# A change to a kernel

A Trainium2 kernel in raw Bass. Each change is traced through the code before it is run; then its result is given, and at the end why.

## The inputs

From the reference program:

~~~python
kernel_name = 'mk_cond_resid_d4_seqx_r2_8e56ab'
~~~

The reference program's inputs, by name, type and shape:

~~~text
x: float32 [2, 2048, 512]
cond_1024: float32 [2, 512]
L0_cond_W1: float32 [512, 512]
L0_cond_b1: float32 [512]
L0_cond_W2: float32 [512, 512]
L0_cond_b2: float32 [512]
L1_cond_Wx: float32 [512, 512]
L1_cond_Wh: float32 [512, 512]
L1_cond_b: float32 [512]
L2_cond_W_router: float32 [8, 1024]
L2_cond_router_bias: float32 [8]
L2_cond_s_w1: float32 [2, 1024, 512]
L2_cond_s_w3: float32 [2, 1024, 512]
L2_cond_s_w2: float32 [2, 512, 1024]
L2_cond_r_w1: float32 [8, 512, 512]
L2_cond_r_w2: float32 [8, 512, 512]
L3_cond_W: float32 [512, 1024]
L3_cond_b: float32 [512]
L3_cond_alpha: float32 [512]
~~~

## The kernel

This version passes the check below. Parts that the changes do not touch are left out, as marked.

~~~python
from contextlib import ExitStack
import numpy as np
import concourse.bass as bass
from concourse import mybir
ALU = mybir.AluOpType
ACT = mybir.ActivationFunctionType
AX = mybir.AxisListType
F32 = mybir.dt.float32
F32R = mybir.dt.float32r
F16 = mybir.dt.float16
I32 = mybir.dt.int32
P = 128
BATCH, TIME, D = 2, 2048, 512
KD = D // P
SEGS = 32
STEPS = TIME // SEGS
LANES = SEGS * BATCH
TOKENS = BATCH * TIME
CHUNK_STEPS = 4
CW = CHUNK_STEPS * LANES
CHUNKS = TOKENS // CW
TOL = 2.0 ** -19
EXPERTS = 8
GW = 512
# ... lines 25 to 29 left out
def scan_layer(nc, name, src, x_in, x_out, cond, ident, ones, warm, rough, leaky, parts, gate=None, ready=None):
    WARM, ROUGH = warm // CHUNK_STEPS, rough // CHUNK_STEPS
    PK = KD // parts
    own = [slice(h * PK, (h + 1) * PK) for h in range(parts)]
# ... lines 34 to 36 left out
    with ExitStack() as ctx:
        sb = lambda n, s, d=F32: ctx.enter_context(nc.sbuf_tensor(f"{name}_{n}", s, d))
        sems = []
        def sem(n):
            sems.append(nc.alloc_semaphore(name=f"{name}_{n}"))
            return sems[-1]
        psum = lambda n, s: ctx.enter_context(nc.psum_tensor(f"{name}_{n}", s, F32))
# ... lines 44 to 53 left out
            scale, inv_scale = sb("scale", [P, 1]), sb("inv_scale", [P, 1])
# ... lines 55 to 62 left out
        acc = [psum(f"acc{i}", [P, KD, CW]) for i in range(2)]
# ... lines 64 to 67 left out
        if gate:
# ... lines 69 to 79 left out
            inv, scl, fac = gate["inv"], gate["scl"], gate["fac"]
# ... lines 81 to 126 left out
        with nc.Block() as block:
# ... lines 128 to 182 left out
            def _(pe):
                def gate_rows(x, w):
                    for k in range(KD):
                        mm = nc.tensor.matmul(pg[0][0:BATCH, :], x[:, k, :], w[:, k, :], start=(k == 0), stop=(k == KD - 1))
                    mm.then_inc(row_mm, 1)
                def gate_turns():
                    for m in range(KD):
                        mm = nc.tensor.matmul(pg[1][:, BATCH * m:BATCH * m + BATCH], grow[:, m * P:(m + 1) * P], ident[0:BATCH, 0:BATCH], start=True, stop=True)
# ... lines 191 to 195 left out
                if gate:
# ... lines 197 to 208 left out
                    for k in range(KD):
                        mm = nc.tensor.matmul(pg[2][0:BATCH, 0:EXPERTS], cond[:, k, :], wrt[:, k, :], start=(k == 0), stop=(k == KD - 1))
# ... lines 211 to 218 left out
                def bulk(q, p, m, rough):
# ... lines 220 to 229 left out
                    cols = slice(m * P, (m + 1) * P)
                    for k in range(KD):
                        for w, x in (((wx_hi, x_hi),) if rough else ((wx_hi, x_hi), (wx_lo, x_hi), (wx_hi, x_lo))):
                            mm = nc.tensor.matmul(acc[p][:, m, :], w[:, k, cols], x[p][:, k, :],
                                                  start=(not gate and m % 2 == 0 and k == 0 and x is x_hi and w is wx_hi), stop=False, skip_group_check=True)
                    if not gate:
                        mm = nc.tensor.matmul(acc[p][:, m, :], b2[:, cols], ones16, start=False, stop=False, skip_group_check=True)
                    if m == KD - 1:
                        mm.then_inc(bulk_done, 1)
                def chunk(q, p, c, o, u, ahead):
                    rough = rough_chunk(q)
                    for j in range(CHUNK_STEPS):
# ... lines 242 to 244 left out
                        def state(ms, ks, w, h, last=False):
                            for m in range(*ms.indices(KD)):
                                for k in range(*ks.indices(KD)):
                                    mm = nc.tensor.matmul(out[m], w[:, k, m * P:(m + 1) * P], h[:, k, at:at + LANES], start=False,
# ... lines 249 to 298 left out
            def _(act):
# ... lines 300 to 335 left out
                def chunk(q, p, c, o, u, ahead):
                    for j in range(CHUNK_STEPS):
                        s = q * CHUNK_STEPS + j
                        cols = slice(j * LANES, (j + 1) * LANES)
# ... lines 340 to 380 left out
            def _(dve):
                done = [0]
                def link(ins):
                    done[0] += 1
                    ins.then_inc(w_chain, 1)
                    dve.wait_ge(w_chain, done[0])
# ... lines 387 to 471 left out
                def chunk(q, p, c, o, u, ahead):
                    for j in range(CHUNK_STEPS):
                        s = q * CHUNK_STEPS + j
                        at = 0 if is_first(c, j) else BATCH
                        cols = slice(j * LANES, (j + 1) * LANES)
# ... lines 477 to 495 left out
                        if o is not None:
                            if j == 0:
                                wait_alone(dve, stored[p], (u + 1) * 16, 16)
                            add = nc.vector.tensor_tensor(xo[p][:, :, cols], xs_chunk(c)[:, :, cols], hist[p][:, :, cols], ALU.add)
# ... lines 500 to 563 left out
HID = 16
# ... lines 565 to 570 left out
SLOT_TILES = (2 * TOKENS + EXPERTS * (P - 1)) // P
SLOTS = SLOT_TILES * P
TILES = TOKENS // P
GROUP_TILES = GW // P
NORMS_S, NORMS_R = 12, 16
PART_GROUPS = 4
ORDER = ((7, 0, 1, 2), (3, 4, 5, 6))
RETURNS = (1, 2, 0, 7)
EARLY = ((4, 8), (5, 9), (0, 10), (1, 10), (2, 11), (3, 11), (7, 12))
ROUGH_CHUNK, ROUGH_STEPS, ROUGH_AT = 2, 28, 35
# ... lines 581 to 585 left out
ROWS_RING = 4
# ... lines 587 to 590 left out
def row_ring(keep, t):
    half = t % ROWS_RING
# ... lines 593 to 621 left out
def shared_part(nc, src, part, keep, x_in, x_out, dram):
    first_part = part == 0
    arena, ident = keep["arena"], keep["ident"]
    inv, scl, fac = keep["inv"], keep["scl"], keep["fac"]
    gsel, slots = keep["gsel"], keep["slots"]
    group = ORDER[part]
    slot = lambda gl: (gl + part) % 2
    ITEMS = PART_GROUPS * HID
    hidden = (lambda i: (i + 1) % HID) if first_part else (lambda i: i)
    LOADED = HID if first_part else HID - 1
    load_tile = lambda q: hidden(q + HID - LOADED)
    with ExitStack() as ctx:
        sb = lambda n, s, d=F32: ctx.enter_context(nc.sbuf_tensor(f"sh{part}_{n}", s, d))
        sem = lambda n: ctx.enter_context(nc.semaphore(f"sh{part}_{n}"))
        psum = lambda n, s: ctx.enter_context(nc.psum_tensor(f"sh{part}_{n}", s, F32))
# ... lines 637 to 649 stand in the diff
            at[0] += 2 * words
            if dtype != F16:
                a = a.bitcast(dtype)
# ... lines 653 to 655 left out
        x_loaded = [sem("x_loaded0"), sem("x_loaded1")]
        xh_ready, xl_ready = sem("xh_ready"), sem("xl_ready")
        p1_filled, p1_free, sig_ready = sem("p1_filled"), sem("p1_free"), sem("sig_ready")
# ... lines 659 to 665 stand in the diff
            la_hi, la_lo = (scratch(KD * GW // 2, "p (k t) -> p k t", F16, k=KD) for _ in range(2))
            turned = scratch(GROUP_TILES * D, "p (j c) -> p j c", F16, j=GROUP_TILES)
            T3 = [P, TILES, EXPERTS]
# ... lines 669 to 690 left out
            at[0] = EBASE + 4 * KD * CW + 2 * KD * GW
            at_lane = [scratch(LISTED * P // 2, "p (i n) -> p i n", F16, i=LISTED) for _ in range(2)]
            in_tile = [scratch(LISTED * (SLOT_TILES + 1) // 2, "p (i n) -> p i n", F16, i=LISTED) for _ in range(2)]
            assert at[0] <= EBASE + 4 * KD * CW + 2 * KD * GW + 2 * GROUP_TILES * D
# ... lines 695 to 698 left out
            const_in, zeroed, list_ready, list_used, listed = sem("const_in"), sem("zeroed"), sem("list_ready"), sem("list_used"), sem("listed")
        else:
            xold = scratch(2 * KD * CW, "p (c k n) -> p c k n", c=2, k=KD)
# ... lines 702 to 712 stand in the diff
        CHOSEN = 13
        COUNTED = CHOSEN + 9
# ... lines 715 to 725 left out
        def split_at(j):
            last = matrix_end(order[j])
            return E_AT + j if last is None else (PART_GROUPS - 1) * HID + (last - 1) + 2
        def stage_load(q):
            if q < LOADED:
                return src["shared_w"][load_tile(q)], TILE
            q -= LOADED
# ... lines 733 to 735 left out
                return src["norms_r"][q].rearrange("p r n -> p (r n)"), MATRIX
            return src["routed_w"][order[q - NORMS_R]], MATRIX
        STAGES = LOADED + (NORMS_R + 2 * EXPERTS if first_part else 2)
# ... lines 739 to 747 stand in the diff
        tile_cols = lambda b, j: b[:, j // 2, :, (j % 2) * P:(j % 2) * P + P]
        with nc.Block() as block:
            @block.sync
            def _(sp):
# ... lines 752 to 757 left out
                    sp.dma_start(stage[q % 2][:, 0:words], what).then_inc(stage_in[q % 2], 16)
                def load_x(gl):
                    if gl >= 2:
# ... lines 761 to 768 stand in the diff
                    if a:
                        sp.wait_ge(la_lo_ready, KD * a)
                    if a == LOOKS - 1:
# ... lines 772 to 774 left out
                def turn_look(a, k):
                    if a and k == 0:
                        sp.wait_ge(xt_stored, 16 * a)
                    for half, (x, ready) in enumerate(((la_hi, la_hi_ready), (la_lo, la_lo_ready))):
                        sp.wait_ge(ready, KD * a + k + 1)
                        c = half * D + k * P
                        sp.dma_start_transpose(turned[:, :, c:c + P], x[:, k, :]).then_inc(row_turned, 16)
                def store_look(a):
                    sp.wait_ge(row_turned, 16 * 2 * KD * (a + 1))
                    sp.dma_start(dram["xt"][a * GW:(a + 1) * GW, :].rearrange("(j p) c -> p j c", p=P), turned).then_inc(xt_stored, 16)
                def load_old(gl):
                    if gl:
                        sp.wait_ge(old_out, 16 * gl)
                    sp.dma_start(xold, x_out[2 * RETURNS[gl]:2 * RETURNS[gl] + 2].rearrange("c p k n -> p c k n")).then_inc(old_in, 16)
                def finished(g):
# ... lines 790 to 792 left out
                    else:
                        sp.wait_ge(old_out, 16 * (RETURNS.index(g) + 1))
                def load_pair(v):
                    c, half = ROUGH_CHUNK + v // 2, v % 2
# ... lines 797 to 801 left out
                    sp.dma_start(scan["z"][v % 2], x_out[c][:, :, half * 2 * LANES:(half + 1) * 2 * LANES]).then_inc(z_in[v % 2], 16)
                def load_chunks(g):
                    sp.wait_ge(h_used, (PART_GROUPS - 1) * HID + (4 * (g + 1) * KD * CW - 1) // (2 * TILE) + 1)
# ... lines 805 to 811 stand in the diff
                    sp.dma_start(brow[:], src["l3_b"]).then_inc(b_in, 16)
                    sp.dma_start(decay[:], src["l3_alpha"]).then_inc(b_in, 16)
                if first_part:
# ... lines 815 to 818 left out
                for n in range(ITEMS):
                    gl, i = divmod(n, HID)
                    if n + LEAD + 1 < (LOADED if first_part else STAGES):
# ... lines 822 to 831 left out
                    if first_part:
# ... lines 833 to 838 left out
                        elif a is not None:
                            store_look(a)
                        if NORM_AT - AHEAD <= n < NORM_AT - AHEAD + NORMS_R:
                            load_stage(LOADED + n - (NORM_AT - AHEAD))
# ... lines 843 to 853 stand in the diff
                        v, second_step = divmod(n - (ROUGH_AT - 2), 2)
                        if 0 <= v < ROUGH_STEPS // 2 and not second_step:
                            load_pair(v)
                        for g, item in EARLY:
                            if n == (PART_GROUPS - 1) * HID + item:
                                load_chunks(g)
                if first_part:
                    sp.wait_ge(stored[0], 16 * (PART_GROUPS // 2))
# ... lines 862 to 865 left out
                else:
                    sp.wait_ge(old_out, 16 * PART_GROUPS)
            @block.tensor
            def _(pe):
                def first(n):
                    gl, i = divmod(n, HID)
                    if i == 0 and gl:
                        pe.wait_ge(xl_ready, KD * (gl + 1 - part))
                    if gl == 0 and n + LOADED > HID:
                        pe.wait_ge(stage_done, n + LOADED - HID + 1)
                    w0 = hidden(i) * 2 * TILE
                    for half in range(2):
                        u = 2 * n + half
                        if u >= P1:
                            pe.wait_ge(p1_free, u - P1 + 1)
                        if first_part and n == 0:
                            pe.wait_ge(lead_done, half + 1)
                        j = 0
                        for k in range(KD):
                            if first_part and u == 0:
                                pe.wait_ge(xl_ready, k + 1)
                            hi = w0 + half * PIECE + k * P
                            for w, x in ((hi, xh), (hi + TILE, xh), (hi, xl)):
                                mm = nc.tensor.matmul(p1[u % P1][:], arena[:, w:w + P], x[slot(gl)][:, :, k, :], start=(j == 0), stop=(j == 3 * KD - 1))
                                j += 1
                        mm.then_inc(p1_filled, 1)
                def second(n):
                    gl, i = divmod(n, HID)
# ... lines 894 to 896 left out
                    if i == 0 and gl:
                        pe.wait_ge(p2_free, KD * gl)
                    w0 = hidden(i) * 2 * TILE + 2 * PIECE
                    for m in range(KD):
                        hi = w0 + m * P
# ... lines 902 to 916 stand in the diff
                        pe.wait_ge(px_free, a)
                    else:
                        pe.wait_ge(wr_ready, 1)
                    for t in range(GROUP_TILES):
                        i = 0
                        for k in range(KD):
                            for x, w in ((la_hi, wr_hi), (la_hi, wr_lo), (la_lo, wr_hi)):
                                mm = nc.tensor.matmul(px[:, t * EXPERTS:(t + 1) * EXPERTS], x[:, k, t * P:(t + 1) * P], w[:, k, :],
                                                      start=(i == 0), stop=(i == 3 * KD - 1))
                                i += 1
                    mm.then_inc(px_filled, 1)
                def spread_max(links, w, turn):
                    pe.wait_ge(chain, links + 2 * turn)
                    if turn == 0:
                        mm = nc.tensor.matmul(px[0:w, 0:P], mxs[:, 0:w], ident[:], start=True, stop=True)
                    else:
                        mm = nc.tensor.matmul(px[:, P:P + w], full[0:w, :], diag[0:w, 0:w], start=True, stop=True)
                    mm.then_inc(hop, 1)
                def rough_step(s):
# ... lines 936 to 942 left out
                    for m in range(KD):
                        cols = slice(m * P, (m + 1) * P)
# ... lines 945 to 947 left out
                    for m in range(KD):
                        nc.tensor.matmul(acc[:, m, :], b2[:, m * P:(m + 1) * P], scan["ones16"][:, 0:LANES], start=False, stop=False, skip_group_check=True)
                    for m in range(KD):
                        for k in range(KD):
                            mm = nc.tensor.matmul(acc[:, m, :], scan["wr_hi"][:, k, m * P:(m + 1) * P], scan["h_hi"][:, k, BATCH:], start=False,
                                                  stop=(k == KD - 1), skip_group_check=True)
                    mm.then_inc(pre_ready, 1)
                if first_part:
                    pe.wait_ge(zeroed, 1)
                for n in range(ITEMS):
# ... lines 958 to 970 stand in the diff
                        pe.wait_ge(chain, 2)
                        nc.tensor.matmul(px[:, P:P + 1], keep["ones"][0:1, :], lk_mx[0:1, 1:2], start=True, stop=True).then_inc(hop, 1)
                    if first_part and n == ROUTE_AT + 2:
                        pe.wait_ge(chain, CHOSEN)
                        for h in range(2):
                            mm = nc.tensor.matmul(px[:, h * P:(h + 1) * P], both[:, h * 16:(h + 1) * 16, :].rearrange("p t e -> p (t e)"), full, start=True, stop=True)
                        mm.then_inc(hop, 1)
                    if first_part and n == ROUTE_AT + 4:
                        pe.wait_ge(chain, COUNTED)
                        for h in range(2):
                            nc.tensor.matmul(px[:, 0:264], counts[:, h, :], offset[:, h, :], start=(h == 0), stop=False)
                        nc.tensor.matmul(px[:, 0:256], upper, both.rearrange("p t e -> p (t e)"), start=False, stop=True).then_inc(hop, 1)
                    u = n - (ROUTE_AT + 8) - 1
                    if first_part and 0 <= u < LISTS:
                        pe.wait_ge(list_ready, u + 1)
                        for i in range(LISTED):
                            mm = nc.tensor.matmul(px[:, 0:SLOT_TILES], at_lane[u % 2][:, i, :], in_tile[u % 2][:, i, 0:SLOT_TILES],
                                                  start=(u == 0 and i == 0), stop=(u == LISTS - 1 and i == LISTED - 1))
                        mm.then_inc(list_used, 1)
                    if first_part and 1 <= n - SCALE_AT <= 2:
# ... lines 991 to 998 stand in the diff
                def split_tile(q):
                    if q >= LEAD:
# ... lines 1001 to 1003 left out
                    nc.scalar.activation(arena[:, w0:w0 + 2 * PIECE], raw[:, 0:2 * PIECE], ACT.Copy, scale=scl[:, 1:2])
                    nc.scalar.activation(arena[:, w0 + 2 * PIECE:w0 + TILE], raw[:, 2 * PIECE:TILE], ACT.Copy, scale=scl[:, 2:3]).then_inc(stage_hi, 1)
                def split_matrix(j):
                    q = LOADED + NORMS_R + j
                    act.wait_ge(stage_in[q % 2], in_stage(q))
                    if j == 0:
                        act.wait_ge(chain, ROUTED + 8)
                        act.wait_ge(xt_stored, 16 * LOOKS)
                    last = matrix_end(order[j])
                    if last is not None:
                        act.wait_ge(h_used, (PART_GROUPS - 1) * HID + last)
                    w0 = RBASE + order[j] * 2 * MATRIX
                    col = 4 + order[j] % 2
                    nc.scalar.activation(arena[:, w0:w0 + MATRIX], stage[q % 2][:], ACT.Copy, scale=scl[:, col:col + 1]).then_inc(stage_hi, 1)
# ... lines 1018 to 1047 left out
                for n in range(ITEMS):
# ... lines 1049 to 1056 left out
                    nc.scalar.copy(h_hi[n % 2][:], full_h[n % 2][:]).then_inc(hh_ready, 1)
                    if n + AHEAD < LOADED:
                        split_tile(n + AHEAD)
                    if first_part:
# ... lines 1061 to 1064 left out
                        elif a is not None:
# ... lines 1066 to 1069 left out
                    elif n == MAX_AT + 5:
                        act.wait_ge(stage_in[LOADED % 2], in_stage(LOADED))
                        act.wait_ge(chain, 6)
                        nc.scalar.activation(scan["wr_hi"][:], wr_raw, ACT.Copy, scale=lk_scale[:, 0:1]).then_inc(wr_hi_ready, 1)
# ... lines 1074 to 1085 stand in the diff
                        act.wait_ge(h_used, ITEMS - 4)
                        for k in range(KD):
                            nc.scalar.copy(scan["x_hi"][c % 2][:, k, :], scan["xs"][:, c, k, :]).then_inc(split_done, 1)
                if first_part:
                    for j in range(2 * EXPERTS):
                        if split_at(j) >= ITEMS:
# ... lines 1092 to 1095 left out
            def _(dve):
                done = [0]
                part_lead = 1 if first_part else 0
                def link(ins):
                    done[0] += 1
                    ins.then_inc(chain, 1)
                    dve.wait_ge(chain, done[0])
# ... lines 1103 to 1122 left out
                def split_x(gl, k):
                    dve.wait_ge(xh_ready, KD * (gl - part) + k + 1)
                    nc.vector.scalar_tensor_tensor(xl[slot(gl)][:, :, k, :], xres[slot(gl)][:, :, k, :], scl[:, 0:1], xh[slot(gl)][:, :, k, :],
                                                   ALU.mult, ALU.subtract).then_inc(xl_ready, 1)
# ... lines 1127 to 1132 left out
                def routed_scales(turn):
# ... lines 1134 to 1138 left out
                    elif turn == 1:
                        dve.wait_ge(hop, 3)
                        link(nc.vector.tensor_reduce(row[0:2, :], px[0:2, 0:P], AX.X, ALU.max))
                        link(nc.vector.tensor_scalar(diag[0:2, 0:2], ident[0:2, 0:2], row[0:2, 0:1], None, ALU.mult))
                    else:
                        dve.wait_ge(hop, 4)
# ... lines 1145 to 1151 stand in the diff
                def choose(turn):
                    one = (one1, one2)[turn]
                    link(nc.vector.tensor_reduce(top, sel, AX.X, ALU.max))
# ... lines 1155 to 1158 left out
                    if turn == 0:
                        link(nc.vector.scalar_tensor_tensor(sel, one1, -1e30, sel, ALU.mult, ALU.add))
# ... lines 1161 to 1188 left out
                def spots_of():
                    link(nc.vector.tensor_tensor(sel, place[:, 0:256].rearrange("p (t e) -> p t e", e=EXPERTS), every(base), ALU.add))
                    for c, one in enumerate((one1, one2)):
                        link(nc.vector.tensor_tensor(key, sel, one, ALU.mult))
                        link(nc.vector.tensor_reduce(spot_f[:, c, :], key, AX.X, ALU.add))
                    link(nc.vector.tensor_copy(slots[:], spot_f))
                def lanes_of():
                    link(nc.vector.tensor_single_scalar(part_i, slots[:], 127, ALU.bitwise_and))
                    link(nc.vector.tensor_copy(part_f, part_i))
                    link(nc.vector.tensor_tensor(whole_f, spot_f, part_f, ALU.subtract))
                def list_part(u):
                    if u >= 2:
                        dve.wait_ge(list_used, u - 1)
                    for i in range(LISTED):
                        c, t = divmod(u * LISTED + i, TILES)
# ... lines 1204 to 1216 stand in the diff
                                                   la_hi[:, k, :].rearrange("p (c n) -> p c n", c=2), ALU.mult, ALU.subtract).then_inc(la_lo_ready, 1)
                def scores(a):
                    dve.wait_ge(px_filled, a + 1)
                    nc.vector.scalar_tensor_tensor(s[:, GROUP_TILES * a:GROUP_TILES * (a + 1), :], px[:, 0:GROUP_TILES * EXPERTS].rearrange("p (t e) -> p t e", e=EXPERTS),
                                                   fac[:, 5:6], keep["lt"][:].unsqueeze(1).broadcast_to([P, GROUP_TILES, EXPERTS]), ALU.mult, ALU.add).then_inc(logits_out, 1)
# ... lines 1222 to 1228 stand in the diff
                    dve.wait_ge(h_used, HID * (gl + 1))
                    if first_part and gl == 0:
# ... lines 1231 to 1237 stand in the diff
                        dve.wait_ge(px_free, LOOKS)
                        dve.wait_ge(xt_stored, 16 * LOOKS)
                        dve.wait_ge(const_in, 32)
                        link(nc.vector.tensor_tensor(sel, s, every(bias), ALU.add))
                        choose(0)
                    elif step == 1:
                        choose(1)
                        link(nc.vector.tensor_tensor(both, one1, one2, ALU.add))
                    elif step == 2:
# ... lines 1247 to 1318 left out
                def rough_sum(s):
# ... lines 1320 to 1324 left out
                    nc.vector.tensor_tensor(scan["gz"], scan["gz"], scan["hd"][:, :, BATCH:], ALU.add).then_inc(arg_ready, 1)
# ... lines 1326 to 1329 left out
                if first_part:
# ... lines 1331 to 1335 left out
                    split_tile(1)
                    dve.wait_ge(wr_hi_ready, 1)
                    nc.vector.scalar_tensor_tensor(wr_lo[:], wrx[:], scl[:, 3:4], wr_hi[:], ALU.mult, ALU.subtract).then_inc(wr_ready, 1)
# ... lines 1339 to 1346 stand in the diff
                    dve.wait_ge(p1_filled, 2 * n + 1)
                    nc.vector.scalar_tensor_tensor(half_h[n % 2][:], sig[n % 2][:], 2.0 ** -41, p1[2 * n % P1][:], ALU.mult, ALU.mult).then_inc(p1_free, 1)
                    dve.wait_ge(p1_filled, 2 * n + 2)
                    dve.wait_ge(p1_free, 2 * n + 1)
                    nc.vector.tensor_tensor(full_h[n % 2][:], half_h[n % 2][:], p1[(2 * n + 1) % P1][:], ALU.mult).then_inc(p1_free, 1)
                    if 4 <= i < 4 + KD and gl + 1 < PART_GROUPS:
                        split_x(gl + 1, i - 4)
                    dve.wait_ge(hh_ready, n + 1)
                    nc.vector.tensor_tensor(h_lo[n % 2][:], full_h[n % 2][:], h_hi[n % 2][:], ALU.subtract).then_inc(h_ready, 1)
# ... lines 1356 to 1364 stand in the diff
                        split_tile(n + AHEAD)
                    if first_part:
# ... lines 1367 to 1370 left out
                        elif a is not None:
# ... lines 1372 to 1376 left out
                        if n == SCALE_AT:
                            dve.wait_ge(stage_done, LOADED + NORMS_R)
                        if 0 <= n - SCALE_AT <= 2:
                            routed_scales(n - SCALE_AT)
                        for j in range(2 * EXPERTS):
# ... lines 1382 to 1389 stand in the diff
                            rough_left(rough)
                        v, half = divmod(n - (ROUGH_AT - 2), 2)
                        if 0 <= v < ROUGH_STEPS // 2 and half:
                            for clip in (True, False):
                                rough_input(v, clip)
                if not first_part:
                    dve.wait_ge(h_used, ITEMS - 2)
# ... lines 1397 to 1405 left out
            def _(pool):
                if first_part:
# ... lines 1408 to 1412 left out
                    pool.wait_ge(p1_filled, 2 * (PART_GROUPS - 1) * HID)
# ... lines 1414 to 1416 left out
                else:
                    nc.gpsimd.memset(b2[:], 0.0).then_inc(b_zeroed, 1)
                    for i in range(2):
                        pool.wait_ge(keep["y_stored"][i], Y_STORED[i])
                    for number in range(8 * PART_GROUPS):
# ... lines 1422 to 1428 stand in the diff
def add_shared(nc, keep, part, slot):
    for m in range(KD):
        x = keep["xres"][slot][:, :, m, :]
        nc.vector.scalar_tensor_tensor(x, keep["p2"][m][:].rearrange("p (c n) -> p c n", c=2), keep["fac"][:, 1:2], x, ALU.mult, ALU.add
                                       ).then_inc(keep["p2_free"][part], 1)
def store_last(sp, keep, part, x_out):
    slot, c = (PART_GROUPS - 1 + part) % 2, 2 * ORDER[part][-1]
    sp.wait_ge(keep["p2_free"][part], KD * PART_GROUPS)
# ... lines 1437 to 1440 left out
def routed_part(nc, src, keep, x_in, x_out, dram):
    arena, ident16, fac = keep["arena"], keep["ident16"], keep["fac"]
# ... lines 1443 to 1447 left out
    with ExitStack() as ctx:
        sb = lambda n, s, d=F32: ctx.enter_context(nc.sbuf_tensor(f"ro_{n}", s, d))
        sem = lambda n: ctx.enter_context(nc.semaphore(f"ro_{n}"))
        psum = lambda n, s, d=F32: ctx.enter_context(nc.psum_tensor(f"ro_{n}", s, d))
# ... lines 1452 to 1456 left out
        pf, py = [psum(f"pf{i}", [P, D]) for i in range(2)], [psum(f"py{i}", [P, D]) for i in range(2)]
        rows_in = keep["rows_in"]
        stage_in, x_loaded, xh_ready, xl_ready = sem("stage_in"), sem("x_loaded"), sem("xh_ready"), sem("xl_ready")
        f_done, g_done, hh_ready, hs_ready, s_done, y_ready = (sem(n) for n in ("f_done", "g_done", "hh_ready", "hs_ready", "s_done", "y_ready"))
        xt_in, ht_in = keep["xt_in"], [sem("ht_in0"), sem("ht_in1")]
        stored = keep["y_stored"]
        with nc.Block() as block:
# ... lines 1464 to 1503 left out
            def _(pe):
                def product(out, a, e, w0):
                    i = 0
                    for k in range(KD):
                        for lhs, w in ((0, 0), (0, MATRIX), (D, 0)):
                            mm = nc.tensor.matmul(out, a[:, lhs + k * P:lhs + (k + 1) * P],
# ... lines 1510 to 1518 left out
                def second(t, e):
                    pe.wait_ge(ht_in[t % 2], 16 * (t // 2 + 1))
                    if t >= 2:
                        pe.wait_ge(y_ready, t - 1)
                    product(py[t % 2][:], ht[t % 2], e, 2 * MATRIX).then_inc(s_done, 1)
# ... lines 1524 to 1532 left out
            def _(act):
                def leave(t):
# ... lines 1535 to 1541 stand in the diff
                        act.wait_ge(hs_ready, t - 1)
                    nc.scalar.activation(h[t % 2], pf[t % 2][:], ACT.Gelu, scale=fac[:, 2:3]).then_inc(g_done, 1)
                    act.wait_ge(g_done, t + 1)
                    if t >= 2:
                        act.wait_ge(ht_in[t % 2], 16 * (t // 2))
                    nc.scalar.activation(hs[t % 2][:, 0:D], h[t % 2], ACT.Copy, scale=fac[:, 3:4]).then_inc(hh_ready, 1)
                    if t >= LAG:
                        leave(t - LAG)
                    if SPLIT_AT <= t < SPLIT_AT + KD:
                        act.wait_ge(x_loaded, 16)
                        nc.scalar.activation(xh[:, :, t - SPLIT_AT, :], xres[:, :, t - SPLIT_AT, :], ACT.Copy, scale=scl[:, 0:1]).then_inc(xh_ready, 1)
# ... lines 1553 to 1565 left out
def build(nc, src, out, x2, x3, dram):
    with ExitStack() as ctx:
        sb = lambda n, s, d=F32: ctx.enter_context(nc.sbuf_tensor(n, s, d))
        ident, ones, ident16 = sb("ident", [P, P]), sb("ones", [4, P]), sb("ident16", [P, P], F16)
        cond, lt, wrx = sb("cond", [P, KD, BATCH]), sb("lt", [P, EXPERTS]), sb("wrx", [P, KD, EXPERTS])
        sums = sb("sums", [P, NORMS_S + NORMS_R, KD])
        inv, scl, fac = sb("inv", [P, 6]), sb("scl", [P, 6]), sb("fac", [P, 6])
# ... lines 1573 to 1578 left out
        sem = lambda n: ctx.enter_context(nc.semaphore(n))
        pair = lambda n, d: [sm(f"{n}{i}", [P, 2, KD, CW], d) for i in range(2)]
        base = nc.sbuf_base
        keep = {**kept, "spent": spent, "x2_stored": x2_stored, "cond": cond, "ident": ident, "ones": ones, "arena": sm("arena", [P, ARENA], F16),
# ... lines 1583 to 1587 left out
                "p2": [ctx.enter_context(nc.psum_tensor(f"p2_{i}", [P, GW], F32)) for i in range(KD)], "p2_free": [sem(f"p2_free{i}") for i in range(2)],
# ... lines 1589 to 1622 left out
    before = each(np.less.outer(e, e).T)
# ... lines 1624 to 1659 left out
~~~

## The check

Each version is built for the chip and then run in the instruction-level simulator with its race detector on. The run must end, and the outputs must be finite and agree with the reference within bounds. A version can fail by a data race, a semaphore race, a deadlock, NaN or inf, wrong values, a read of memory that it has not written, or a refusal by the build. The simulator fills memory that was never written with NaN and refuses most reads of bytes that still belong to an earlier tile.

## Change 1, to the kernel above

~~~diff
--- before.py
+++ after.py
@@ -637,13 +637,13 @@
         stage, xres, xh, xl = (keep[n] for n in ("stage", "xres", "xh", "xl"))
         sig = [sb(f"sig{i}", [P, GW]) for i in range(2)]
         half_h = [sb(f"half_h{i}", [P, GW]) for i in range(2)]
-        full_h = [sb(f"full_h{i}", [P, GW]) for i in range(2)]
+        full_h = half_h
         h_hi = [sb(f"h_hi{i}", [P, GW], F16) for i in range(2)]
         h_lo = [sb(f"h_lo{i}", [P, GW], F16) for i in range(2)]
-        P1 = 3 if first_part else 2
+        P1 = 3
         p1 = [psum(f"p1_{i}", [P, GW]) for i in range(P1)]
         p2 = keep["p2"]
-        px = psum("px", [P, GW])
+        px = psum("px" if first_part else "acc", [P, GW])
         at = [EBASE]
         def scratch(words, dims=None, dtype=F32, **sizes):
             a = arena[:, at[0]:at[0] + 2 * words]
@@ -659,7 +659,8 @@
         hh_ready, h_ready, h_used = sem("hh_ready"), sem("h_ready"), sem("h_used")
         p2_free = keep["p2_free"][part]
         stored, STORED = keep["stored"], 0 if first_part else 16 * (PART_GROUPS // 2)
-        px_filled, px_free = sem("px_filled"), sem("px_free")
+        if first_part:
+            px_filled, px_free = sem("px_filled"), sem("px_free")
         chain, hop = sem("chain"), sem("hop")
         if first_part:
             la = scratch(2 * KD * CW, "p (c k n) -> p c k n", c=2, k=KD)
@@ -702,11 +703,13 @@
             ya, yb = [scratch(D) for _ in range(2)], [scratch(D) for _ in range(2)]
             y_in = [sem("y_in0"), sem("y_in1")]
             y_part, y_ready, old_in, old_out = sem("y_part"), sem("y_ready"), sem("old_in"), sem("old_out")
+            pair_hi, pair_ready, y_turned, y_half, y_added = (sem(n) for n in ("pair_hi", "pair_ready", "y_turned", "y_half", "y_added"))
             scan, cond = keep["scan"], keep["cond"]
             brow, b_lo, b2, decay, lk_scale, lk_mx = (keep[n] for n in ("brow", "b_lo", "b2", "decay", "lk_scale", "lk_mx"))
             wr_raw, wx_raw = (stage[q % 2][:].rearrange("p (k n) -> p k n", k=KD) for q in (LOADED, LOADED + 1))
             b_in, b_zeroed, wr_hi_ready, wx_hi_ready, b_lo_ready, split_done = (sem(n) for n in ("b_in", "b_zeroed", "wr_hi_ready", "wx_hi_ready", "b_lo_ready", "split_done"))
-            acc = psum("acc", [P, KD, LANES])
+            acc = px[:, 0:KD * LANES].rearrange("p (k n) -> p k n", k=KD)
+            pair16, turned = sb("pair16", [P, 2 * D], F16), sb("turned", [P, 2 * D], F16)
             z_in, rough_room, x16_ready = [sem("z_in0"), sem("z_in1")], sem("rough_room"), sem("x16_ready")
             pre_ready, g_ready, gz_ready, arg_ready, hi_ready, hd_ready = (
                 sem(n) for n in ("pre_ready", "g_ready", "gz_ready", "arg_ready", "hi_ready", "hd_ready"))
@@ -739,9 +742,13 @@
         in_stage = lambda q: 16 * ((q - LEAD) // 2 + 1) if q >= LEAD else 0
         MAX_AT = HID + GROUP_TILES * 2 + 1
         SCALE_STEPS = (0, 2, 4, 6, 7, 8, 9)
-        def jobs(n):
+        def returned(n):
             gl, i = divmod(n, HID)
-            return [(8 * gl + i - 1, gl, "own" if i > GROUP_TILES else "old", (i - 1) % GROUP_TILES)] if 1 <= i <= 8 else ()
+            step = 1 if gl == PART_GROUPS - 1 else 2
+            j, rest = divmod(i - 1, step)
+            if not 0 <= n < ITEMS or rest or not 0 <= j < 2 * GROUP_TILES:
+                return None
+            return 2 * GROUP_TILES * gl + j, gl, "own" if j >= GROUP_TILES else "old", j % GROUP_TILES
         def look(n):
             a, i = divmod(n - look_at(0), 3)
             return (a, i) if 0 <= a < LOOKS else (None, None)
@@ -761,8 +768,15 @@
                         sp.wait_ge(stored[slot(gl)], STORED + 16 * (gl // 2))
                     c = 2 * group[gl]
                     sp.dma_start(xres[slot(gl)][:], x_in[c:c + 2].rearrange("c p k n -> p c k n")).then_inc(x_loaded[slot(gl)], 16)
+                def turn_rows(number):
+                    if number:
+                        sp.wait_ge(y_added, number)
+                    sp.wait_ge(pair_ready, number + 1)
+                    sp.dma_start_transpose(turned[:].rearrange("p (q n) -> p q n", n=P), pair16[:]).then_inc(y_turned, 16)
                 def store_x(gl):
                     sp.wait_ge(p2_free, KD * (gl + 1))
+                    if not first_part:
+                        sp.wait_ge(y_added, 2 * GROUP_TILES * (gl + 1))
                     c = 2 * group[gl]
                     sp.dma_start(x_out[c:c + 2].rearrange("c p k n -> p c k n"), xres[slot(gl)][:]).then_inc(stored[slot(gl)], 16)
                 def load_look(a):
@@ -805,7 +819,7 @@
                     finished(g)
                     sp.dma_start(scan["xs"][:, 2 * g:2 * g + 2], x_out[2 * g:2 * g + 2].rearrange("c p k n -> p c k n")).then_inc(keep["lk_loaded"][g], 16)
                 def store_old(gl):
-                    sp.wait_ge(px_free, 8 * gl + GROUP_TILES)
+                    sp.wait_ge(y_added, 2 * GROUP_TILES * gl + GROUP_TILES)
                     sp.dma_start(x_out[2 * RETURNS[gl]:2 * RETURNS[gl] + 2].rearrange("c p k n -> p c k n"), xold).then_inc(old_out, 16)
                 if not first_part:
                     load_old(0)
@@ -843,11 +857,13 @@
                         for j in range(2 * EXPERTS):
                             if n == min(split_at(j) - 2, ITEMS - 1):
                                 load_stage(LOADED + NORMS_R + j)
-                    elif i == 6:
+                    elif i == 9:
                         store_old(gl)
                         if gl + 1 < PART_GROUPS:
                             load_old(gl + 1)
                     if not first_part:
+                        if returned(n):
+                            turn_rows(returned(n)[0])
                         if n == MAX_AT + 6:
                             sp.wait_ge(b_lo_ready, 1)
                             sp.dma_start(b2[1:2, :], b_lo[:]).then_inc(b_in, 16)
@@ -902,15 +918,6 @@
                         for j, (w, h) in enumerate(((hi, h_hi), (hi + TILE, h_hi), (hi, h_lo))):
                             mm = nc.tensor.matmul(p2[m][:], arena[:, w:w + P], h[n % 2][:], start=(i == 0 and j == 0), stop=(i == HID - 1 and j == 2))
                     mm.then_inc(h_used, 1)
-                def job(number, a, kind, j):
-                    if number:
-                        pe.wait_ge(px_free, number)
-                    if not first_part and number == 2 * 8:
-                        pe.wait_ge(chain, 3)
-                    pe.wait_ge(y_ready, number + 1)
-                    for k in range(KD):
-                        mm = nc.tensor.transpose(px[:, k * P:(k + 1) * P], yb[number % 2][:, k * P:(k + 1) * P], ident[:])
-                    mm.then_inc(px_filled, 1)
                 def logits(a):
                     pe.wait_ge(la_lo_ready, KD * (a + 1))
                     if a:
@@ -958,13 +965,9 @@
                     first(n)
                     if not first_part and 0 <= n - ROUGH_AT < ROUGH_STEPS:
                         rough_step(n - ROUGH_AT)
-                    todo = () if first_part else jobs(n)
-                    if todo:
-                        job(*todo[0])
                     if first_part and look(n)[1] == 2:
                         logits(look(n)[0])
                     if not first_part and n == MAX_AT + 2:
-                        pe.wait_ge(px_free, 16)
                         pe.wait_ge(chain, 1)
                         nc.tensor.matmul(px[0:1, 0:P], lk_mx[:, 0:1], ident[:], start=True, stop=True).then_inc(hop, 1)
                     if not first_part and n == MAX_AT + 4:
@@ -991,8 +994,6 @@
                         spread_max(ROUTED + 2, 2, n - SCALE_AT - 1)
                     if n:
                         second(n - 1)
-                    if len(todo) > 1:
-                        job(*todo[1])
                 second(ITEMS - 1)
             @block.scalar
             def _(act):
@@ -1074,12 +1075,23 @@
                     elif n == MAX_AT + 6:
                         act.wait_ge(stage_in[(LOADED + 1) % 2], in_stage(LOADED + 1))
                         nc.scalar.activation(scan["wx_hi"][:], wx_raw, ACT.Copy, scale=lk_scale[:, 0:1]).then_inc(wx_hi_ready, 1)
+                    if not first_part and returned(n):
+                        number = returned(n)[0]
+                        act.wait_ge(y_ready, number + 1)
+                        if number:
+                            act.wait_ge(y_turned, 16 * number)
+                        nc.scalar.copy(pair16[:, 0:D], yb[number % 2]).then_inc(pair_hi, 1)
                     if not first_part and 0 <= n - ROUGH_AT < ROUGH_STEPS:
                         step = n - ROUGH_AT
                         act.wait_ge(pre_ready, step + 1)
                         nc.scalar.activation(scan["gt"], acc[:], ACT.Sigmoid, scale=keep["lk_inv"][:, 0:1]).then_inc(g_ready, 1)
                         act.wait_ge(arg_ready, step + 1)
                         nc.scalar.activation(scan["h_hi"][:, :, BATCH:], scan["gz"], ACT.Tanh).then_inc(hi_ready, 1)
+                    if not first_part and returned(n + 1):
+                        number, a, kind, j = returned(n + 1)
+                        t = (group[a] if kind == "own" else RETURNS[a]) * GROUP_TILES + j
+                        act.wait_ge(y_in[number % 2], 32 * (number // 2 + 1))
+                        nc.scalar.activation(ya[number % 2], ya[number % 2], ACT.Copy, scale=gsel[:, 0, t:t + 1]).then_inc(y_part, 1)
                     if not first_part and n >= ITEMS - 2:
                         c = ROUGH_CHUNK + ROUGH_STEPS // CHUNK_STEPS + n - (ITEMS - 2)
                         act.wait_ge(keep["lk_loaded"][c // 2], 16)
@@ -1145,7 +1157,7 @@
                         scales(4, 2)
                         link(nc.vector.tensor_tensor(fac[:, 2:3], inv[:, 0:1], inv[:, 4:5], ALU.mult))
                         link(nc.vector.scalar_tensor_tensor(fac[:, 3:4], scl[:, 0:1], 2.0 ** -13, scl[:, 4:5], ALU.mult, ALU.mult))
-                        link(nc.vector.scalar_tensor_tensor(fac[:, 4:5], fac[:, 2:3], 2.0 ** 13, inv[:, 5:6], ALU.mult, ALU.mult))
+                        link(nc.vector.scalar_tensor_tensor(fac[:, 4:5], fac[:, 2:3], 2.0 ** 25, inv[:, 5:6], ALU.mult, ALU.mult))
                 if first_part:
                     wide = lambda a: a.unsqueeze(2).broadcast_to(T3)
                     every = lambda a: a.unsqueeze(1).broadcast_to(T3)
@@ -1204,13 +1216,22 @@
                         nc.vector.tensor_scalar(at_lane[u % 2][:, i, :], lanes, part_f[:, c, t:t + 1], token[:, t:t + 1], ALU.is_equal, ALU.mult)
                         one = nc.vector.tensor_scalar(in_tile[u % 2][:, i, 0:SLOT_TILES], starts, whole_f[:, c, t:t + 1], None, ALU.is_equal)
                     one.then_inc(list_ready, 1)
-                def job(number, a, kind, j):
+                def add_rows(number, a, kind, j):
                     dst = xres[slot(a)] if kind == "own" else xold
                     if kind == "old" and j == 0:
                         dve.wait_ge(old_in, 16 * (a + 1))
-                    dve.wait_ge(px_filled, number + 1)
+                    if a:
+                        dve.wait_ge(p2_free, KD * a)
+                    dve.wait_ge(y_turned, 16 * (number + 1))
                     cols = tile_cols(dst, j)
-                    nc.vector.tensor_tensor(cols, cols, px[:].rearrange("p (k n) -> p k n", k=KD), ALU.add).then_inc(px_free, 1)
+                    for half, signal in enumerate((y_half, y_added)):
+                        part_t = turned[:, half * D:(half + 1) * D].rearrange("p (k n) -> p k n", k=KD)
+                        nc.vector.scalar_tensor_tensor(cols, part_t, fac[:, 4:5], cols, ALU.mult, ALU.add).then_inc(signal, 1)
+                        if half == 0:
+                            dve.wait_ge(y_half, number + 1)
+                def low_rows(number):
+                    dve.wait_ge(pair_hi, number + 1)
+                    nc.vector.tensor_tensor(pair16[:, D:2 * D], yb[number % 2], pair16[:, 0:D], ALU.subtract).then_inc(pair_ready, 1)
                 def split_look(a, k):
                     dve.wait_ge(la_hi_ready, KD * a + k + 1)
                     nc.vector.scalar_tensor_tensor(la_lo[:, k, :].rearrange("p (c n) -> p c n", c=2), la[:, :, k, :], scl[:, 0:1],
@@ -1222,7 +1243,6 @@
                 def weigh(number, a, kind, j):
                     t = (group[a] if kind == "own" else RETURNS[a]) * GROUP_TILES + j
                     dve.wait_ge(y_in[number % 2], 32 * (number // 2 + 1))
-                    nc.vector.tensor_scalar(ya[number % 2], ya[number % 2], gsel[:, 0, t:t + 1], None, ALU.mult).then_inc(y_part, 1)
                     dve.wait_ge(y_part, number + 1)
                     nc.vector.scalar_tensor_tensor(yb[number % 2], yb[number % 2], gsel[:, 1, t:t + 1], ya[number % 2], ALU.mult, ALU.add).then_inc(y_ready, 1)
                 def leave(gl):
@@ -1231,7 +1251,7 @@
                         for s_in in keep["x2_stored"]:
                             dve.wait_ge(s_in, X2_STORED)
                     if not first_part:
-                        dve.wait_ge(px_free, 8 * (gl + 1))
+                        dve.wait_ge(y_added, 2 * GROUP_TILES * (gl + 1))
                     add_shared(nc, keep, part, slot(gl))
                 def route(step):
                     if step == 0:
@@ -1339,8 +1359,6 @@
                 else:
                     for q in range(LEAD):
                         split_tile(q)
-                if not first_part:
-                    weigh(*jobs(1)[0])
                 for n in range(ITEMS):
                     gl, i = divmod(n, HID)
                     dve.wait_ge(sig_ready, n + 1)
@@ -1356,9 +1374,10 @@
                     rough = n - ROUGH_AT if not first_part and 0 <= n - ROUGH_AT < ROUGH_STEPS else None
                     if rough is not None:
                         rough_sum(rough)
-                    if not first_part:
-                        for todo in jobs(n):
-                            job(*todo)
+                    if not first_part and returned(n):
+                        low_rows(returned(n)[0])
+                    if not first_part and returned(n - 1):
+                        add_rows(*returned(n - 1))
                     if i == 0 and gl:
                         leave(gl - 1)
                     if n + AHEAD < LOADED:
@@ -1382,8 +1401,8 @@
                             if n == split_at(j):
                                 split_matrix(j)
                     else:
-                        for ahead in (jobs(n + 1) if n + 1 < ITEMS and n else ()):
-                            weigh(*ahead)
+                        if returned(n + 1):
+                            weigh(*returned(n + 1))
                         if n - MAX_AT in SCALE_STEPS:
                             scan_scale(SCALE_STEPS.index(n - MAX_AT))
                         if rough is not None:
@@ -1422,7 +1441,7 @@
                         gl, i = divmod(number, 8)
                         t = (group[gl] if i >= GROUP_TILES else RETURNS[gl]) * GROUP_TILES + i % GROUP_TILES
                         if number >= 2:
-                            pool.wait_ge(px_filled, number - 1)
+                            pool.wait_ge(pair_ready, number - 1)
                         for c, y in enumerate((ya, yb)):
                             nc.gpsimd.indirect_dma_start(y[number % 2], None, dram["y"], bass.IndirectOffsetOnAxis(ap=slots[:, c, t:t + 1], axis=0)
                                                          ).then_inc(y_in[number % 2], 16)
@@ -1535,7 +1554,7 @@
                     act.wait_ge(s_done, t + 1)
                     if t >= 2:
                         act.wait_ge(stored[t % 2], 16 * (t // 2))
-                    nc.scalar.activation(y[t % 2], py[t % 2][:], ACT.Copy, scale=fac[:, 4:5]).then_inc(y_ready, 1)
+                    nc.scalar.activation(y[t % 2], py[t % 2][:], ACT.Copy, scale=2.0 ** -12).then_inc(y_ready, 1)
                 for t in range(SLOT_TILES):
                     act.wait_ge(f_done, t + 1)
                     if t >= 2:
~~~

### Trace

1. The diff, hunk by hunk.
   - `full_h` becomes an alias of `half_h`, `P1` is 3 in both parts, and part 1's `px` is named "acc".
   - `px_filled`/`px_free` exist only in part 0. Five semaphores and `pair16`, `turned` are new, and `acc` becomes a view of `px`.
   - `returned(n)` replaces `jobs`. SP gains `turn_rows`, and `store_x`, `store_old` wait on `y_added`, with `store_old` at i == 9.
   - PE loses `job` and its waits. ACT gains the `pair16` copy and the `ya` scaling.
   - DVE gains `low_rows` and `add_rows`. `weigh` loses its first multiply, and `leave` waits on `y_added`.
   - Pool waits on `pair_ready`. Routed `y` is scaled by 2^-12, and `fac[:, 4:5]` by 2^25.

2. Space. SBUF in part 1: two `full_h` of 2 KiB go, and `pair16` and `turned` of 2 KiB each come, net 0. PSUM: 4 banks `p2`, 3 `p1`, 1 `px`, which is 8. Before it was 4 + 2 + 1 + 1. The `acc` view covers 0:256 of 512 columns and rearranges to [P, 4, 64]. Both spaces fit.

3. Is the alias `full_h = half_h` safe? The multiply reads and writes `half_h[n % 2]` after `dve.wait_ge(p1_free, 2 * n + 1)`, so the first write has landed. ACT's copy is covered by `hh_ready` n + 1, waited before the `h_lo` subtract. The next write, at n + 2, waits `p1_filled` 2(n + 2) + 1. PE issues first(n + 2) after second(n), whose product reads `h_lo`; its waits (lines 894 to 896) are left out. DVE's own FIFO and the intervening operations also put the old read before the new write in program order, but the ordering rests on that chain through PE. No fault appears.

4. Do `px` and `acc` collide in the shared bank? PE writes `px[0:1, 0:P]` at n = 27 and `px[:, P:P + 1]` at n = 29, with `chain` 2 before the second. Rough steps begin at n = 35. `wr_hi` is made by ACT after `chain` 6, which covers the scale reads that precede it. The waits at the head of `rough_step` are left out, but its matmuls consume `wr_hi`. The removed `chain` 3 wait guarded only the deleted `job`, and no transpose now writes the bank.

5. Values of `returned`. For gl 0 to 2 the step is 2: i = 1, 3, 5, 7 are old j 0 to 3, and i = 9 to 15 are own. n = 1 gives 0, n = 15 gives 7, n = 17 gives 8, n = 47 gives 23. For gl = 3 the step is 1: n = 49 gives 24 and n = 56 gives 31. n = 0, -1 and 64 give None. All 32 numbers occur once, matching `8 * PART_GROUPS` in Pool, and the tuple for number 0 is truthy.

6. The `ya`/`yb` chain. Number 0: ACT at n = 0 waits `y_in` 32, scales `ya`, and sets `y_part` 1. DVE at n = 0 waits both and writes `yb` (`y_ready` 1). At n = 1 ACT copies the high half (`pair_hi` 1) and DVE subtracts (`pair_ready` 1). Pool's gather of number 2 waits `pair_ready` 1: `weigh(0)` is before it through `y_ready` and `pair_hi`, and the subtract is itself the increment. Each buffer is free.

7. `pair16` and `turned` reuse. ACT's copy for `number` waits `y_turned` 16·number, so the earlier DMA has read both halves, and DVE's lower half inherits that through `pair_hi`. SP's turn waits `y_added` number, set by the second half-add, which itself waited `y_half`. Only one transpose is in flight, so `y_turned` cannot be met by a mix. The Trainium skill warns that transposes on two streams corrupt each other; in part 1 the printed lines transpose on SP alone.

8. Layout. Output q, n at partition p is `pair16[n, q·128 + p]`, the convention of `turn_look`. q 0 to 3 are the high half and 4 to 7 the low, so `part_t` as (k n) matches `tile_cols`, [P, 4, 128]. The dtype is fp16 with 128 partitions, as the transpose requires.

9. Is there a cycle at step 1, n = 50 (number 25)? ACT waits `y_ready` 26 from DVE n = 49 and `y_turned` 400 from SP n = 49. That turn (24) waits `y_added` 24, set by add 23 at DVE n = 48. ACT then does the rough sigmoid, DVE's `rough_sum`, `low_rows`, then `add_rows(24)`. SP's turn 25 waits `y_added` 25, which that add supplies. `weigh` at DVE n waits `y_part`, which ACT issues after its tanh, whose `arg_ready` came earlier in DVE n. No cycle.

10. Can ACT's `chain` 6 wait at n = 30 now block DVE? DVE at n = 30 needs `y_part` 16 from ACT n = 30, after that wait. `SCALE_STEPS` puts steps at 25, 27, 29, 31. DVE n = 31 already needed `hh_ready` from ACT n = 31 before its step, so `chain` 6 must be reached by n = 29. The new wait sits after that point.

11. Stores. Old j 3 is added at DVE i = 8 (i = 5 for gl 3), and `store_old` at i = 9 waits 8gl + 4 before turning the first own row. Own j 3 is added at i = 0 of the next group, ahead of `leave(gl)` in code, which also waits 8(gl + 1). `store_x` waits both counts. `load_chunks(7)` at item 12 follows `store_old(3)` at item 9. `load_pair` for group 2 at n = 41 follows `store_old(1)` at n = 25. The last `turn_rows`, n = 56, precedes `load_chunks(4)` in the same SP iteration.

12. Numbers. 2^-12 · 2^25 = 2^13, the old factor, and the gates are linear between. Does fp16 overflow in `pair16`? The factors 2^-41 and 2^-13 suggest operands normed to about 2^14 and h to 2^15. A typical `py` is then near 2^24, times 2^-12 near 2^12, under 65504. The high and low halves keep about 22 bits. `scales` is left out, so the margin is an estimate. `fac[:, 4:5]` is written in part 0 and no printed line rewrites it.

13. Weighing. No ordering fault, cycle or unwritten read was found. The riskiest new access is the in-place double add from `turned`, closed by `dve.wait_ge(y_half, number + 1)` and by `sp.wait_ge(y_added, number)`. What remains is the fp16 range and unseen lines. The forecast is a pass.

Verdict before the run: it passes the check (chance of passing: 80 in 100).

### Result

The version failed with a data race.

~~~text
RaceCondition: Single-core race (core 0)
READ(arena) without proper synchronization with prior op WRITE(arena) which is Activation instruction #746, but this READ is only synchronized with Activation instructions through #745.
Prior Instruction I-26464 : ACT Activation out=[dt.float16@arena_set+3072:[[69632, 128], [1, 1024]]] in=[dt.float32@stage0_set:[[2048, 128], [1, 1024]], 0, dt.float32@scl_set+1:[[6, 128], [1, 1]], 0] func=ActivationFunctionType.Copy 
Current Instruction I-22903 :  PE Matmult out=[dt.float32@sh1_p1_2_set:[[512, 128], [1, 512]]] in=[dt.float16@xh1_set:[[2048, 128], [1024, 2], [1, 256]], dt.float16@arena_set+3072:[[69632, 128], [1, 128]]] start_tensor_calc=True stop_tensor_calc=False tile_size=(128, 128) tile_position=(0, 0) 
~~~

## Why change 1 failed

Another version passed the same check. Against the failing version:

~~~diff
--- before.py
+++ after.py
@@ -887,7 +887,7 @@
                     gl, i = divmod(n, HID)
                     if i == 0 and gl:
                         pe.wait_ge(xl_ready, KD * (gl + 1 - part))
-                    if gl == 0 and n + LOADED > HID:
+                    if gl == 0 and n and n + LOADED >= HID:
                         pe.wait_ge(stage_done, n + LOADED - HID + 1)
                     w0 = hidden(i) * 2 * TILE
                     for half in range(2):
~~~

The read is part 1's first matmul of item 1. `sh1_p1_2` is `p1[u % P1]` at u = 2, so n = 1 and half 0. The message's write and read cover 1024 and 128 fp16 elements per partition at `arena` +3072, which is `hidden(1) * 2 * TILE`, with TILE 1536 by that offset.

In part 1 `LOADED` is 15 and `load_tile(0)` is `hidden(1)`, so stage tile 0 is first used at n = 1. The guard `if gl == 0 and n + LOADED > HID:` tests 16 > 16 there and issues no `stage_done` wait. Only n = 2 starts waiting.

The passing kernel hid this hole: with `P1` 2, `u >= P1` held at u = 2 and PE ran `pe.wait_ge(p1_free, 1)`. DVE gives that increment after its `split_tile` calls for `range(LEAD)`, which likely wait on ACT's `stage_hi`. `P1 = 3` makes 2 >= 3 false, so no wait remains.

The repair's `n and n + LOADED >= HID` adds `stage_done` 1 at n = 1, leaving n = 0 and part 0 unchanged. It cures the missing order. The deciding rule is code plus message; the Trainium skill adds that engines run independently unless a semaphore orders them, so a chip could multiply by stale weights (not run).

The trace in hindsight. No step visited the waits in `first`. Step 1 recorded that `P1` is 3 in both parts, and step 2 only counted its banks. Nobody asked which wait `P1` governs: `if u >= P1:` followed by `pe.wait_ge(p1_free, u - P1 + 1)`. It was assumed that a deeper ring needs only space.

Running u = 0 to 3 shows that u = 2 loses its wait. Beside it, `n + LOADED > HID` with `LOADED` 15 gives 16 > 16 at n = 1, while `load_tile(0)` is 1, so that item's weights are freshly staged and unguarded. Both lines are printed.

Step 13's "No ordering fault" was therefore false. Step 3 also named "DVE's own FIFO" for reuse of `half_h`. That hazard is a write after a read, while the skill page's warning about DVE order concerns a read after a write, so the page does not show the step wrong. No fault there was reported. Step 11's placements hold for gl 0 to 2 only: in group 3 the own rows are turned from i = 5, before `store_old` at i = 9, and own j 3 is added at i = 9 (n = 57); the printed `y_added` wait in `store_old` still covers the old rows. The counts in steps 5, 9 and 10 agree with the code.

To carry over. When a change deepens a buffer ring, run by hand the first uses whose free-slot wait disappears, and check whether that wait was also the only order behind another operand, such as staged weights.
